# A change to a kernel

A Trainium2 kernel in raw Bass. Each change is traced through the code before it is run; then its result is given, and at the end why.

## The inputs

From the reference program:

~~~python
kernel_name = 'mk_gnn_preln_d1_gnn_r8_719f78'
~~~

The reference program's inputs, by name, type and shape:

~~~text
x: float32 [12500, 128]
src: int32 [212500]
dst: int32 [212500]
edge_attr_128: float32 [212500, 128]
edge_weight1: float32 [212500, 1]
L0_gnn_Wq: float32 [128, 128]
L0_gnn_bq: float32 [128]
L0_gnn_Wk: float32 [128, 128]
L0_gnn_bk: float32 [128]
L0_gnn_Wv: float32 [128, 128]
L0_gnn_bv: float32 [128]
L0_gnn_Wo: float32 [128, 128]
L0_gnn_bo: float32 [128]
L0_gnn_lam: float32 []
~~~

## The kernel

This version passes the check below. Parts that the changes do not touch are left out, as marked.

~~~python
import itertools
from contextlib import ExitStack
import concourse.bass as bass
from concourse import mybir
ALU = mybir.AluOpType
ACT = mybir.ActivationFunctionType
AX_X = mybir.AxisListType.X
F32 = mybir.dt.float32
I32 = mybir.dt.int32
BF16 = mybir.dt.bfloat16
P = 128
N, E, F = 12500, 212500, 128
H, D = 8, 16
SCALE = 1.0 / D ** 0.5
EPS = 1e-5
SLOPE = 0.1
NT = -(-N // P)
NPAD = P * NT
HALF = NT // 14
NSTEP = NT // HALF
NCH = -(-E // (P * P))
T = NCH * P
EPAD = P * T
SUP = 16
NSUP = P // SUP
GRP = 4
NG = SUP // GRP
QUAD = 4
RING = 2 * NG
RST = 4
A = 3
CH = A * H
W1 = P + 1
ROW = 3 * CH
BIG = 2.0 ** 100
NN = NT + 1
NCOL = NCH * NSUP
NQUAD = NCOL // QUAD
NGRP = NCOL * NG
LB = 11
NB = NN // LB
TINY = 2.0 ** -63
assert NCOL >= NN and NB * LB == NN and NB % 2 and NCOL % QUAD == 0 and SUP * H == P
def need(eng, sem, n):
    if not isinstance(n, int) or n > 0:
        eng.wait_ge(sem, n)
def gnn_kernel(nc, x, idx, dst_rows, dst_prev, dst_first, tile_first, ea, dist, wqvT, bqv, wkT, bk, woT, bo, lam,
               ident_in, iota_in, ramp_in, node_in, heads_in, out):
    q_tab = nc.dram_tensor("q_tab", (NPAD + P, F), F32, kind="Internal").ap()
    near_tab = nc.dram_tensor("near_tab", (NSUP, NCH, SUP, P), BF16, kind="Internal").ap()
    v_tab = nc.dram_tensor("v_tab", (NPAD, F), F32, kind="Internal").ap()
    pa_tab = nc.dram_tensor("pa_tab", (P, NCH, (A + 1) * W1), F32, kind="Internal").ap()
    state = nc.dram_tensor("state", (EPAD, ROW), F32, kind="Internal").ap()
# ... lines 54 to 58 left out
    with ExitStack() as ctx:
        def sb(name, shape, dt=F32):
            return ctx.enter_context(nc.sbuf_tensor(name, shape, dt))
        def sem(name):
            return ctx.enter_context(nc.semaphore(name))
# ... lines 64 to 84 left out
        def count(dve, m):
            dve.wait_ge(rows_in[m % 2], 16 * LB * (m // 2 + 1))
            need(dve, rows_used, m)
            nc.vector.tensor_tensor(le[:, :, :], rows_i[:, m % 2, :].rearrange("p (l i) -> p l i", i=P),
                                    nid[:, m * LB:(m + 1) * LB].unsqueeze(2).to_broadcast([P, LB, P]), ALU.is_le
                                    ).then_inc(le_ready, 1)
            dve.wait_ge(le_ready, m + 1)
            nc.vector.tensor_reduce(cnt[:, m * LB:(m + 1) * LB], le[:, :, :], AX_X, ALU.add).then_inc(rows_used, 1)
# ... lines 93 to 95 left out
def node_pass(nc, env):
# ... lines 97 to 104 left out
    NLOAD = 9
    PARTS = (range(0, HALF // 2 + 1), range(HALF // 2 + 1, HALF))
    with ExitStack() as ctx:
        def sb(name, shape, dt=F32):
            return ctx.enter_context(nc.sbuf_tensor(name, shape, dt))
        def psum(name, shape):
            return ctx.enter_context(nc.psum_tensor(name, shape, F32))
        def sem(name):
            return ctx.enter_context(nc.semaphore(name))
        xs = sb("xs", [P, NT, F])
# ... lines 115 to 123 left out
        hT_ps = psum("hT_ps", [P, 2, 8, P])
# ... lines 125 to 131 left out
        ones = sb("ones", [P, NN], BF16)
# ... lines 133 to 155 left out
        def by_chunk(tile):
            return tile.rearrange("p (c i) -> p c i", i=P)
# ... lines 158 to 194 left out
        def _(sp):
            def load(k, b):
                need(sp, stat_step, k - 1)
                sp.dma_start(xs[:, bass.ds(k * HALF, HALF), :].rearrange("p t f -> p (t f)"),
                             x_v[:, bass.ds(k * HALF * F, HALF * F)]).then_inc(x_in[b], 16)
            def store(k, b):
                sp.wait_ge(qv_copied, 2 * k + 2)
                sp.dma_start(q_v[:, bass.ds(k * HALF * F, HALF * F)], qs[:, b, :, :]).then_inc(q_out[b], 16)
                sp.dma_start(v_v[:, bass.ds(k * HALF * F, HALF * F)], vs[:, b, :, :]).then_inc(q_out[b], 16)
            sp.dma_start(first_i[:, :], dst_first.rearrange("o (p c) -> (o p) c", c=NCH)).then_inc(first_in, 16)
            sp.dma_start(ramp[:, :], env["ramp_in"].to_broadcast([P, P])).then_inc(first_in, 16)
            load(0, 0)
            sp.dma_start(dst_i[:, 0, :], dst_rows.rearrange("(p c) i -> p (c i)", p=P)).then_inc(dst_in, 16)
            load(1, 1)
            load(2, 0)
            load(3, 1)
            sp.dma_start(dst_i[:, 1, :], dst_prev).then_inc(prev_in, 16)
            sp.dma_start(dist_sb[:, :], env["dist"]).then_inc(dist_in, 16)
            load(4, 0)
            for q in range(QUAD):
                sp.dma_start(idx_sb[:, q, :], idx[q]).then_inc(idx_in[q], 16)
            sp.dma_start(bases[:, :], env["tile_first"]).then_inc(bases_in, 16)
            with sp.Fori(0, NSTEP // 2 - 3) as w:
                for b in range(2):
                    load(2 * w + 5 + b, 1 - b)
                    store(2 * w + b, b)
            load(NSTEP - 1, 1)
            for k in range(NSTEP - 6, NSTEP):
                store(k, k % 2)
            sp.wait_ge(zeros_ready, 1)
            sp.dma_start(q_tab[NPAD:NPAD + P, :], zeros[:, :]).then_inc(zeros_out, 16)
            sp.wait_ge(near_ready, 1)
            for a in range(NSUP):
                sp.dma_start(near_tab.rearrange("a c m i -> a m c i")[a], near[a * SUP:(a + 1) * SUP, :, :]
                             ).then_inc(near_out, 16)
            sp.wait_ge(pa_ready, 3)
            for a in range(A - 1):
                sp.dma_start(pa_tab[:, :, a * W1:(a + 1) * W1], pa[:, :, 0, :]).then_inc(pa_out, 16)
            sp.dma_start(pa_tab[:, :, (A - 1) * W1:], pa[:, :, :, :].rearrange("p c k i -> p c (k i)")
                         ).then_inc(pa_out, 16)
            sp.wait_ge(near_out, 16 * NSUP)
            sp.wait_ge(pa_out, 16 * A)
            sp.wait_ge(zeros_out, 16)
            for b in range(2):
                sp.wait_ge(q_out[b], 32 * (NSTEP // 2))
            sp.wait_ge(consts, 16 * NLOAD)
            sp.wait_ge(bases_in, 16)
        @block.scalar
        def _(act):
            act.dma_start(ident[:, :], env["ident_in"]).then_inc(consts, 16)
            act.dma_start(wqv_sb[:, :], env["wqvT"]).then_inc(consts, 16)
            act.dma_start(bqv_sb[:, :], env["bqv"].to_broadcast([P, 2 * F])).then_inc(consts, 16)
            act.dma_start(lam_sb[:, :], env["lam"].to_broadcast([P, 1])).then_inc(consts, 16)
            act.dma_start(nid[:, :], env["iota_in"]).then_inc(consts, 16)
            act.dma_start(wk_sb[:, :], env["wkT"]).then_inc(consts, 16)
            act.dma_start(bk_col[:, :], env["bk"]).then_inc(consts, 16)
            act.dma_start(heads[:, :, :].rearrange("p g m -> p (g m)"), env["heads_in"]).then_inc(consts, 16)
            act.dma_start(node_col[:, :], env["node_in"]).then_inc(consts, 16)
            def spread(k, b):
                act.wait_ge(mv_ready, k + 1)
                nc.scalar.activation(sd[:, bass.ds(k * HALF, HALF)], mv[:, b, :, 1], ACT.Sqrt,
                                     bias=eps_sb[:, 0:1]).then_inc(sd_ready, 1)
            def norm_relu(k, b):
                act.wait_ge(nmr_ready, k + 1)
                for j in range(HALF):
                    n = bass.ds(k * HALF + j, 1)
                    h = nc.scalar.activation(hb[:, b, j, :], xs[:, n, :].rearrange("p o f -> p (o f)"), ACT.Relu,
                                             bias=nmr[:, n], scale=rstd[:, n])
                h.then_inc(h_ready, 1)
            def copy_turned(k, b):
                act.wait_ge(hT_ready, k + 1)
                need(act, qv_ready, 2 * k - 2)
                nc.scalar.copy(hT[:, b, :, :], hT_ps[:, b, 0:HALF, :]).then_inc(hT_copied, 1)
            act.wait_ge(made, 1)
            spread(0, 0)
            spread(1, 1)
            norm_relu(0, 0)
            spread(2, 0)
            norm_relu(1, 1)
            copy_turned(0, 0)
            spread(3, 1)
            norm_relu(2, 0)
            with act.Fori(1, NSTEP // 2 - 1) as w:
                copy_turned(2 * w - 1, 1)
                spread(2 * w + 2, 0)
                norm_relu(2 * w + 1, 1)
                copy_turned(2 * w, 0)
                spread(2 * w + 3, 1)
                norm_relu(2 * w + 2, 0)
            copy_turned(NSTEP - 3, 1)
            norm_relu(NSTEP - 1, 1)
            copy_turned(NSTEP - 2, 0)
            copy_turned(NSTEP - 1, 1)
            act.wait_ge(clipped_ready, 1)
            nc.scalar.activation(clipped[:, :], clipped[:, :], ACT.Ln).then_inc(ln_ready, 1)
            act.wait_ge(ln_ready, 1)
            nc.scalar.activation(power[:, :], clipped[:, :], ACT.Exp, scale=lam_sb[:, 0:1]).then_inc(power_ready, 1)
        @block.tensor
        def _(pe):
            def turn(k, b):
                pe.wait_ge(h_ready, k + 1)
                need(pe, hT_copied, k - 1)
                for j in range(HALF):
                    t = nc.tensor.transpose(hT_ps[:, b, j, :], hb[:, b, j, :], ident[:, :])
                t.then_inc(hT_ready, 1)
            def project(k, b):
                pe.wait_ge(hT_copied, k + 1)
                for part, tiles in enumerate(PARTS):
                    need(pe, qv_copied, 2 * k - 1 + part)
                    for j in tiles:
                        m = nc.tensor.matmul(qv_ps[:, j, :], hT[:, b, j, :], wqv_sb[:, :], start=True, stop=True)
                    m.then_inc(qv_ready, 1)
            pe.wait_ge(marks_ready, 4)
            for c in range(NCH):
                nc.tensor.matmul(tiles_ps, at_row[:, c, :], under_col[:, c, :], start=c == 0, stop=False)
            for c in range(NCH):
                m = nc.tensor.matmul(tiles_ps, over_row[:, c, :], ones[:, :], start=False, stop=c == NCH - 1)
            m.then_inc(tiles_counted, 1)
            pe.wait_ge(consts, 16 * NLOAD)
            turn(0, 0)
            pe.wait_ge(tiles_ready, 2)
            turn(1, 1)
            project(0, 0)
            with pe.Fori(1, NSTEP // 2) as w:
                turn(2 * w, 0)
                project(2 * w - 1, 1)
                turn(2 * w + 1, 1)
                project(2 * w, 0)
            project(NSTEP - 1, 1)
        @block.gpsimd
        def _(pool):
            def batch(m):
                pool.wait_ge(tiles_ready, 2)
                need(pool, rows_used, m - 1)
                pool.sem_inc(pool_turns, 1)
                for j in range(LB):
                    pool.indirect_dma_start(out=rows_i[:, m % 2, j * P:(j + 1) * P], out_offset=None, in_=dst_rows,
                                            in_offset=bass.IndirectOffsetOnAxis(
                                                ap=tile_i[:, m * LB + j:m * LB + j + 1], axis=0)
                                            ).then_inc(rows_in[m % 2], 16)
            nc.gpsimd.memset(pa[:, :, 0, 0:1], -BIG).then_inc(pa_ready, 1)
            nc.gpsimd.memset(pa[:, :, 1, 0:1], 0.0).then_inc(pa_ready, 1)
            for m in range(NB):
                batch(m)
        @block.vector
        def _(dve):
            nc.vector.memset(eps_sb[:, :], EPS).then_inc(made, 1)
            nc.vector.memset(zeros[:, :], 0.0).then_inc(zeros_ready, 1)
            nc.vector.memset(ones[:, :], 1.0).then_inc(marks_ready, 1)
            def mark_tiles():
                part, row, col = (first_f[:, k, :] for k in range(3))
                def against(n, tile):
                    return ramp[:, 0:n].unsqueeze(1).to_broadcast([P, NCH, n]), tile.unsqueeze(2).to_broadcast([P, NCH, n])
                dve.wait_ge(first_in, 32)
                nc.vector.tensor_copy(part, first_i[:, :]).then_inc(first_step, 1)
                dve.wait_ge(first_step, 1)
                nc.vector.tensor_scalar(row, part, 1.0 / NT, 0.5 / NT - 0.5, ALU.mult, ALU.add).then_inc(first_step, 1)
                dve.wait_ge(first_step, 2)
                nc.vector.tensor_copy(first_i[:, :], row).then_inc(first_step, 1)
# ... lines 354 to 362 left out
            def take_tiles():
                dve.wait_ge(tiles_counted, 1)
                nc.vector.tensor_scalar(tile_f[:, :], tiles_ps, -1.0, 0.0, ALU.add, ALU.max).then_inc(tiles_ready, 1)
                dve.wait_ge(tiles_ready, 1)
                nc.vector.tensor_copy(tile_i[:, :], tile_f[:, :]).then_inc(tiles_ready, 1)
            def normalise(k, b):
                dve.wait_ge(sd_ready, k + 1)
                n = bass.ds(k * HALF, HALF)
                nc.vector.reciprocal(rstd[:, n], sd[:, n]).then_inc(rstd_ready, 1)
                dve.wait_ge(rstd_ready, k + 1)
                nc.vector.scalar_tensor_tensor(out=nmr[:, n], in0=mv[:, b, :, 0], scalar=-1.0, in1=rstd[:, n],
                                               op0=ALU.mult, op1=ALU.mult).then_inc(nmr_ready, 1)
            def node_stats(k, w, b):
                dve.wait_ge(x_in[b], 16 * (w + 1))
                for j in range(HALF):
                    s = nc.vector.bn_stats(stats[:, b, j, :],
                                           xs[:, bass.ds(k * HALF + j, 1), :].rearrange("p o f -> p (o f)"))
                s.then_inc(stat_step, 1)
                dve.wait_ge(stat_step, k + 1)
                need(dve, nmr_ready, k - 1)
                dve.sem_inc(dve_turns, 1)
                for j in range(HALF):
                    a = nc.vector.bn_aggr(mv[:, b, j, :], stats[:, b, j, :])
                a.then_inc(mv_ready, 1)
            def take_qv(k, w, b):
                need(dve, q_out[b], 32 * w)
                for part, tiles in enumerate(PARTS):
                    dve.wait_ge(qv_ready, 2 * k + 1 + part)
                    j0, j1 = tiles[0], tiles[-1] + 1
                    for o, c0 in ((qs, 0), (vs, F)):
                        c = nc.vector.tensor_tensor(o[:, b, j0:j1, :], qv_ps[:, j0:j1, c0:c0 + F],
                                                    bqv_sb[:, None, c0:c0 + F].to_broadcast([P, j1 - j0, F]),
                                                    ALU.add)
                    c.then_inc(qv_copied, 1)
            def pair(w, ahead):
                for b in range(2):
                    k = 2 * w + b
                    if ahead > b:
                        node_stats(k + 3, w + 1 + b, 1 - b)
                    if ahead >= b:
                        normalise(k + 2, b)
                    take_qv(k, w, b)
            def marks():
# ... lines 406 to 409 left out
                dve.wait_ge(step, 3)
                nc.vector.tensor_scalar(pen, by_chunk(same[:, :]), -1.0, BIG, ALU.add, ALU.mult).then_inc(step, 1)
                nc.vector.tensor_tensor(mine[:, :], dst_i[:, 0, :], nfirst[:, 1:2].to_broadcast([P, T]), ALU.is_equal
                                        ).then_inc(step, 1)
# ... lines 414 to 417 left out
                nc.vector.tensor_scalar(nfirst[:, 2:3], nfirst[:, 0:1], float(T), -1.0, ALU.is_equal, ALU.add
                                        ).then_inc(step, 1)
                nc.vector.tensor_scalar(nfirst[:, 3:4], nfirst[:, 0:1], -1.0, None, ALU.add).then_inc(step, 1)
                dve.wait_ge(step, 9)
                nc.vector.scalar_tensor_tensor(out=whole_pen[:, :], in0=nfirst[:, 2:3], scalar=BIG, in1=cont_pen[:, :],
                                               op0=ALU.mult, op1=ALU.add).then_inc(step, 1)
                nc.vector.tensor_copy(at_i[:, 0:1], nfirst[:, 3:4]).then_inc(step, 1)
                dve.wait_ge(step, 11)
                nc.vector.tensor_scalar(at_i[:, 1:2], at_i[:, 0:1], P - 1, None, ALU.bitwise_and).then_inc(step, 1)
                dve.wait_ge(step, 12)
                nc.vector.tensor_copy(at_f[:, 0:1], at_i[:, 1:2]).then_inc(step, 1)
                dve.wait_ge(step, 13)
                nc.vector.tensor_tensor(at_f[:, 1:2], nfirst[:, 3:4], at_f[:, 0:1], ALU.subtract).then_inc(step, 1)
                nc.vector.scalar_tensor_tensor(out=at_f[:, 2:3], in0=at_f[:, 0:1], scalar=float(SUP),
                                               in1=nid[:, NCOL:NCOL + 1], op0=ALU.mult, op1=ALU.add).then_inc(step, 1)
                dve.wait_ge(step, 15)
                nc.vector.scalar_tensor_tensor(out=at_f[:, 0:1], in0=at_f[:, 1:2], scalar=float(P), in1=at_f[:, 2:3],
                                               op0=ALU.mult, op1=ALU.add).then_inc(step, 1)
                dve.wait_ge(step, 16)
                nc.vector.tensor_copy(fix_i[:, :], at_f[:, 0:1]).then_inc(step, 1)
                dve.wait_ge(dist_in, 16)
                nc.vector.tensor_scalar(clipped[:, :], dist_sb[:, :], TINY, None, ALU.max).then_inc(clipped_ready, 1)
                nc.vector.tensor_scalar(keep[:, :], dist_sb[:, :], TINY, lam0[:, 0:1], ALU.is_ge, ALU.max
                                        ).then_inc(step, 1)
# ... lines 442 to 451 left out
            dve.wait_ge(consts, 16 * NLOAD)
            nc.vector.tensor_scalar(lam0[:, :], lam_sb[:, :], 0.0, None, ALU.is_le).then_inc(step, 1)
            pair(0, 2)
            for w in range(1, NSTEP // 2):
# ... lines 456 to 460 left out
            dve.wait_ge(power_ready, 1)
            nc.vector.tensor_tensor(att, by_chunk(power[:, :]), by_chunk(keep[:, :]), ALU.mult).then_inc(pa_ready, 1)
            count(dve, NB - 3)
def edge_pass(nc, env):
# ... lines 465 to 471 left out
    with ExitStack() as ctx:
        def sb(name, shape, dt=F32):
            return ctx.enter_context(nc.sbuf_tensor(name, shape, dt))
        def psum(name, shape):
            return ctx.enter_context(nc.psum_tensor(name, shape, F32))
        def sem(name):
            return ctx.enter_context(nc.semaphore(name))
# ... lines 479 to 498 left out
        def part_of(at, k, n):
            return flat[:, at:at + k * n].rearrange("p (k n) -> p k n", k=k)
# ... lines 501 to 563 left out
        def over_units(eng, unit):
            for q in range(QUAD):
                unit(0, q)
            with eng.Fori(1, NQUAD - 1) as h:
                for q in range(QUAD):
                    unit(h, q)
            for q in range(QUAD):
                unit(NQUAD - 1, q)
        def exists(h, q, m):
            return not (isinstance(h, int) and not 0 <= NG * (QUAD * h + q) + m < NGRP)
        def slot(q, m):
            return (NG * q + m) % RING, (NG * q + m) // RING
        def scanned(h, q):
            return None if isinstance(h, int) and QUAD * h + q < 1 else QUAD * h + q - 1
        @block.sync
        def _(sp):
            def unit(h, q):
                u = QUAD * h + q
                if not isinstance(h, int) or h > 0:
                    sp.wait_ge(qs_turned, NG * (u - QUAD + 1))
                    sp.dma_start(idx_sb[:, q, :], idx[bass.ds(u, 1), :, :].rearrange("a p n -> (a p) n")
                                 ).then_inc(idx_in[q], 16)
                need(sp, onehot_ready, NG * (u - QUAD + 1))
                sp.dma_start(near_sb[:, q, :, :].rearrange("p m i -> p (m i)"),
                             near_tab[bass.ds(u % NSUP, 1), bass.ds(u // NSUP, 1), :, :].rearrange(
                                 "a c m i -> (a c) (m i)").to_broadcast([P, SUP * P])).then_inc(near_in[q], 16)
                need(sp, k_ready, NG * (u - QUAD + 1))
                sp.dma_start(ea_sb[:, q, :], ea[bass.ds(u, 1), :, :].rearrange("a p n -> (a p) n")
                             ).then_inc(ea_in[q], 16)
                for g in range(NG):
                    r, _ = slot(q, g)
                    _, base = nc.values_load_multi_w_load_instructions(
                        bases[0:1, bass.ds(u * SUP + g * GRP, GRP)], engines=(mybir.EngineType.SP,),
                        min_val=0, max_val=N, skip_runtime_bounds_check_because="dst is a node's number")
                    need(sp, qd_ready, NG * u + g - RING + 1)
                    for j in range(GRP):
                        sp.dma_start(window[:, r, j, :], q_tab[bass.ds(base[j], P), :]).then_inc(window_in[r], 16)
                need(sp, weighted_ready, u - QUAD + 1)
                sp.dma_start(pa_sb[:, q, :, :].rearrange("p k i -> p (k i)"),
                             pa_tab[bass.ds(u % NSUP * SUP, SUP), bass.ds(u // NSUP, 1), :].to_broadcast(
                                 [SUP, H, (A + 1) * W1])).then_inc(pa_in[q], 16)
            over_units(sp, unit)
            for b in range(2):
                sp.wait_ge(rows_out[b], 16 * (NCOL // 2))
            sp.dma_start(ends_rows[:, :, :].rearrange("p k c -> p (k c)"), state_u[NCOL - NSUP:NCOL, P - 1, :, :]
                         ).then_inc(ends_in, 16)
            sp.wait_ge(ends_in, 16)
        @block.gpsimd
        def _(pool):
            def unit(h, q):
                u = QUAD * h + q
                pool.wait_ge(idx_in[q], 16 * (h + 1))
                for g in range(NG):
                    r, _ = slot(q, g)
                    need(pool, qs_turned, NG * u + g - RING + 1)
                    pool.sem_inc(pool_turns, 1)
                    for j in range(GRP):
                        pool.indirect_dma_start(
                            out=qsrc[:, r, j, :], out_offset=None, in_=q_tab,
                            in_offset=bass.IndirectOffsetOnAxis(
                                ap=idx_sb[:, q, g * GRP + j:g * GRP + j + 1], axis=0)
                        ).then_inc(q_in[r], 16)
            over_units(pool, unit)
            for b in range(2):
                pool.wait_ge(rows_out[b], 16 * (NCOL // 2))
            pool.indirect_dma_start(out=fix[:, :, :].rearrange("p k c -> p (k c)"), out_offset=None, in_=state,
                                    in_offset=bass.IndirectOffsetOnAxis(ap=fix_i[:, 0:1], axis=0)
                                    ).then_inc(fix_in, 16)
            pool.wait_ge(fixed_ready, 1)
            pool.indirect_dma_start(out=state, out_offset=bass.IndirectOffsetOnAxis(ap=fix_i[:, 0:1], axis=0),
                                    in_=fixed[:, :, :].rearrange("p k c -> p (k c)"), in_offset=None
                                    ).then_inc(fix_out, 16)
            pool.wait_ge(fix_out, 16)
        @block.tensor
        def _(pe):
            def sums_of_heads(h, q, m):
                n = NG * (QUAD * h + q) + m
                g = m % NG
                pe.wait_ge(prods_ready, n + 1)
                if g == 0:
                    need(pe, logits_used, QUAD * h + q + m // NG)
                for j in range(GRP):
                    t = nc.tensor.matmul(lg_ps[2 * SUP * j:2 * SUP * (j + 1), :, 1:W1], heads[:, g, :],
                                         prod[:, m % 2, :, j * P:(j + 1) * P], start=g == 0, stop=g == NG - 1)
                t.then_inc(heads_summed, 1)
            def keys(h, q, m):
                n = NG * (QUAD * h + q) + m
                p, g = (q + m // NG) % QUAD, m % NG
                if g == 0:
                    pe.wait_ge(ea_in[p], 16 * (h + (q + m // NG) // QUAD + 1))
                need(pe, kd_ready, n - 1)
                nc.tensor.matmul(k_ps[:, m % 2, :], wk_sb[:, :], ea_sb[:, p, g * GRP * P:(g + 1) * GRP * P],
                                 start=True, stop=True).then_inc(k_ready, 1)
            def pick(h, q, m):
                n = NG * (QUAD * h + q) + m
                r, w = slot(q, m)
                pe.wait_ge(window_in[r], 16 * GRP * (2 * h + w + 1))
                need(pe, qd_copied, n)
                pe.wait_ge(onehot_ready, n + 1)
                for j in range(GRP):
                    at = slice(j * P, (j + 1) * P)
                    t = nc.tensor.matmul(qd_ps[:, at], window[:, r, j, :], onehot[:, m % 2, at], start=True, stop=True)
                t.then_inc(qd_ready, 1)
            def turn(h, q, m):
                n = NG * (QUAD * h + q) + m
                r, w = slot(q, m)
                need(pe, prods_ready, n - 1)
                pe.wait_ge(q_in[r], 16 * GRP * (2 * h + w + 1))
                for j in range(GRP):
                    t = nc.tensor.transpose(qs_ps[:, m % 2, j * P:(j + 1) * P], qsrc[:, r, j, :], ident[:, :])
                t.then_inc(qs_turned, 1)
            def turn_sums(v, b, k):
                if k == 0:
                    pe.wait_ge(max_copied, v + 1)
                else:
                    pe.wait_ge(sums_ready, v + 1)
                need(pe, rows_ready, 3 * v + k)
                for a in range(A):
                    t = nc.tensor.transpose(t_ps[:, a * P:(a + 1) * P], sums[:, b, k, a, 1:W1],
                                            ident[:, :])
                t.then_inc(sums_turned, 1)
            def unit(h, q):
                v = scanned(h, q)
                for g in range(NG):
                    if exists(h, q, g + 1):
                        turn(h, q, g + 1)
                    if g < 3 and v is not None and (not isinstance(v, int) or v > 0):
                        turn_sums(v - 1, q % 2, g)
                    if exists(h, q, g + 1):
                        pick(h, q, g + 1)
                        keys(h, q, g + 1)
                    if exists(h, q, g - 1):
                        sums_of_heads(h, q, g - 1)
# ... lines 697 to 717 left out
        def _(act):
            def take_k(h, q, m):
                n = NG * (QUAD * h + q) + m
                act.wait_ge(k_ready, n + 1)
                need(act, prods_ready, n - 1)
                nc.scalar.activation(kq[:, m % 2, 0, :], k_ps[:, m % 2, :], ACT.Identity, bias=bk_col[:, 0:1]
                                     ).then_inc(k_copied, 1)
            def take_qd(h, q, m):
                n = NG * (QUAD * h + q) + m
                act.wait_ge(qd_ready, n + 1)
                nc.scalar.copy(kq[:, m % 2, 1, :], qd_ps[:, :]).then_inc(qd_copied, 1)
            def seed(v):
                act.wait_ge(heads_summed, NG * (v + 1))
                need(act, held_ready, v - 1)
                nc.scalar.copy(lg_ps[:, :, 0], held[:, bass.ds(v % NSUP, 1), 0, :].rearrange("p s a -> p (s a)"))
                need(act, sums_ready, v)
                nc.scalar.copy(terms[:, 0:2, :, 0], held[:, bass.ds(v % NSUP, 1), 1:3, :].rearrange(
                    "p s k a -> p (s k) a")).then_inc(terms_ready, 1)
            def take_max(v, b):
                act.wait_ge(max_ready, v + 1)
                nc.scalar.copy(sums[:, b, 0, :, :], max_ps[:, :, :]).then_inc(max_copied, 1)
            def exps(v):
                act.wait_ge(diffs_ready, v + 1)
                nc.scalar.activation(terms[:, 0, :, 1:W1], diffs[:, 1, :, 1:W1], ACT.Exp, scale=SCALE)
                nc.scalar.activation(max_ps[:, :, :], diffs[:, 0, :, :], ACT.Exp, scale=SCALE).then_inc(exps_ready, 1)
            def take_rows(v, b, k):
                act.wait_ge(sums_turned, 3 * v + k + 1)
                if k == 0:
                    need(act, rows_out[b], 16 * (v // 2))
                nc.scalar.copy(rows[:, b, :, k * CH:(k + 1) * CH].rearrange("p r (a h) -> p a r h", a=A),
                               t_ps[:, 0:A * P].rearrange("p (a r h) -> p a r h", a=A, h=H)
                               ).then_inc(rows_ready, 1)
            def hold(v, b):
                nc.scalar.copy(held[:, bass.ds(v % NSUP, 1), :, :].rearrange("p s k a -> p (s k) a"),
                               sums[:, b, :, :, P]).then_inc(held_ready, 1)
            def store(v, b):
                act.wait_ge(rows_ready, 3 * (v + 1))
                act.dma_start(state_u[bass.ds(v, 1), :, :, :].rearrange("u p r k -> (u p) (r k)"),
                              rows[:, b, :, :].rearrange("p r k -> p (r k)")).then_inc(rows_out[b], 16)
            def finish_unit(v, b):
                take_rows(v, b, 2)
                hold(v, b)
                store(v, b)
# ... lines 761 to 796 left out
        def _(dve):
# ... lines 798 to 800 left out
            def pick_mask(h, q, m):
                n = NG * (QUAD * h + q) + m
                p, g = (q + m // NG) % QUAD, m % NG
                if g == 0:
                    dve.wait_ge(near_in[p], 16 * (h + (q + m // NG) // QUAD + 1))
                need(dve, qd_ready, n - 1)
                nc.vector.tensor_scalar(onehot[:, m % 2, :].rearrange("p (j i) -> p j i", j=GRP),
                                        near_sb[:, p, :, :].rearrange("p (j g) i -> p g j i", g=NG)[:, g, :, :],
                                        node_col[:, 0:1], None, ALU.is_equal, ALU.add, accum_out=picked[:, m % 2:m % 2 + 1]
                                        ).then_inc(onehot_ready, 1)
            def products(h, q, g):
                n = NG * (QUAD * h + q) + g
                dve.wait_ge(k_copied, n + 1)
                dve.wait_ge(qd_copied, n + 1)
                need(dve, heads_summed, n - 1)
                nc.vector.scalar_tensor_tensor(out=prod[:, g % 2, 2, :], in0=k_ps[:, g % 2, :], scalar=bk_col[:, 0:1],
                                               in1=kq[:, g % 2, 1, :], op0=ALU.add, op1=ALU.mult
                                               ).then_inc(kd_ready, 1)
                dve.wait_ge(qs_turned, n + 1)
                nc.vector.tensor_tensor(prod[:, g % 2, 0:2, :],
                                        qs_ps[:, g % 2, :].unsqueeze(1).to_broadcast([P, 2, GRP * P]),
                                        kq[:, g % 2, :, :], ALU.mult).then_inc(prods_ready, 1)
            def running_max(v, p, n, b):
                dve.wait_ge(terms_ready, v + 1)
# ... lines 825 to 840 left out
            def running_sums(v, p, b):
                dve.wait_ge(exps_ready, v + 1)
                nc.vector.tensor_tensor(terms[:, 1, :, 1:W1], terms[:, 0, :, 1:W1],
                                        pa_sb[:, p, A, 1:W1].unsqueeze(1).to_broadcast([P, A, P]), ALU.mult
                                        ).then_inc(weighted_ready, 1)
                dve.wait_ge(weighted_ready, v + 1)
                for k in (1, 2):
                    s = nc.vector.tensor_tensor_scan(sums[:, b, k, :, :].rearrange("p a i -> p (a i)"),
                                                     max_ps[:, :, :].rearrange("p a i -> p (a i)"),
                                                     terms[:, k - 1, :, :].rearrange("p a i -> p (a i)"), 0.0,
                                                     ALU.mult, ALU.add)
                s.then_inc(sums_ready, 1)
            def unit(h, q):
                v = scanned(h, q)
                p, n = (q - 1) % QUAD, h + (q + QUAD - 1) // QUAD
                for g in range(NG):
                    products(h, q, g)
                    if exists(h, q, g + 2):
                        pick_mask(h, q, g + 2)
                    if g == 0 and v is not None:
                        running_max(v, p, n, 1 - q % 2)
                    if g == 3 and v is not None:
                        running_sums(v, p, 1 - q % 2)
# ... lines 864 to 895 left out
            def join_fix():
                dve.wait_ge(join_step, 6)
                dve.wait_ge(fix_in, 16)
                nc.vector.tensor_tensor(best[:, :], carry[:, 0, :], fix[:, 0, :], ALU.max).then_inc(join_step, 1)
                dve.wait_ge(join_step, 7)
                nc.vector.tensor_tensor(cdiff[:, 0, :], carry[:, 0, :], best[:, :], ALU.subtract)
# ... lines 902 to 904 left out
                for k in range(2):
                    nc.vector.tensor_tensor(part[:, k, 0, :], carry[:, 1 + k, :], cfac[:, 0, :], ALU.mult)
                    m = nc.vector.tensor_tensor(part[:, k, 1, :], fix[:, 1 + k, :], cfac[:, 1, :], ALU.mult)
                m.then_inc(join_step, 1)
                dve.wait_ge(join_step, 8)
# ... lines 910 to 912 left out
            def place(m0, m1):
# ... lines 914 to 916 left out
                dve.wait_ge(step, 1)
                nc.vector.tensor_scalar(at, last_f[:, m0 + 1:m1 + 1], -1.0, 0.0, ALU.add, ALU.max
                                        ).then_inc(edge_step, 1)
                dve.wait_ge(edge_step, 1)
                nc.vector.tensor_copy(e_i, at).then_inc(edge_step, 1)
                dve.wait_ge(edge_step, 2)
                nc.vector.tensor_scalar(low_i, e_i, P - 1, None, ALU.bitwise_and).then_inc(edge_step, 1)
                dve.wait_ge(edge_step, 3)
                nc.vector.tensor_copy(low, low_i).then_inc(edge_step, 1)
                dve.wait_ge(edge_step, 4)
                nc.vector.tensor_tensor(tile, at, low, ALU.subtract).then_inc(edge_step, 1)
                dve.wait_ge(edge_step, 5)
                nc.vector.tensor_scalar(row, tile, 1.0 / (P * NCH), 0.5 / NCH - 0.5, ALU.mult, ALU.add
                                        ).then_inc(edge_step, 1)
                dve.wait_ge(edge_step, 6)
# ... lines 932 to 934 left out
                dve.wait_ge(edge_step, 8)
                nc.vector.scalar_tensor_tensor(out=left, in0=row, scalar=-float(T), in1=tile, op0=ALU.mult, op1=ALU.add
                                               ).then_inc(edge_step, 1)
                dve.wait_ge(edge_step, 9)
                nc.vector.tensor_scalar(over, left, float(T), None, ALU.is_ge).then_inc(edge_step, 1)
                dve.wait_ge(edge_step, 10)
                nc.vector.tensor_tensor(row, row, over, ALU.add).then_inc(edge_step, 1)
                nc.vector.scalar_tensor_tensor(out=left, in0=over, scalar=-float(T), in1=left, op0=ALU.mult,
                                               op1=ALU.add).then_inc(edge_step, 1)
                dve.wait_ge(edge_step, 12)
                nc.vector.tensor_copy(row_i, row).then_inc(edge_step, 1)
                dve.wait_ge(edge_step, 13)
                nc.vector.tensor_scalar(four_i, row_i, SUP - 1, None, ALU.bitwise_and).then_inc(edge_step, 1)
                dve.wait_ge(edge_step, 14)
                nc.vector.tensor_copy(four, four_i).then_inc(edge_step, 1)
                dve.wait_ge(edge_step, 15)
                nc.vector.tensor_tensor(sofar, left, row, ALU.add).then_inc(edge_step, 1)
                dve.wait_ge(edge_step, 16)
                nc.vector.tensor_tensor(sofar, sofar, four, ALU.subtract).then_inc(edge_step, 1)
                dve.wait_ge(edge_step, 17)
                nc.vector.scalar_tensor_tensor(out=four, in0=low, scalar=float(SUP), in1=four, op0=ALU.mult,
                                               op1=ALU.add).then_inc(edge_step, 1)
                dve.wait_ge(edge_step, 18)
                nc.vector.scalar_tensor_tensor(out=at, in0=sofar, scalar=float(P), in1=four, op0=ALU.mult, op1=ALU.add
                                               ).then_inc(edge_step, 1)
                dve.wait_ge(edge_step, 19)
                nc.vector.tensor_copy(last_i[:, m0 + 1:m1 + 1], at).then_inc(edge_step, 1)
            for m in range(NB - 2, NB):
                count(dve, m)
            dve.wait_ge(env["rows_used"], NB)
            nc.vector.scalar_tensor_tensor(out=last_f[:, :], in0=tile_f[:, :], scalar=float(P), in1=cnt[:, :],
                                           op0=ALU.mult, op1=ALU.add).then_inc(step, 1)
            dve.wait_ge(step, 1)
            nc.vector.tensor_tensor(has[:, :], last_f[:, 1:NN], last_f[:, 0:NT], ALU.is_gt)
            place(0, NT)
            pick_mask(0, 0, 0)
            pick_mask(0, 0, 1)
            over_units(dve, unit)
            running_max(NCOL - 1, QUAD - 1, NQUAD, 1)
            running_sums(NCOL - 1, QUAD - 1, 1)
            nc.vector.tensor_copy(pens[:, 0, :], whole_pen[:, 0:1].to_broadcast([P, CH])).then_inc(pens_ready, 1)
            nc.vector.tensor_copy(pens[:, 1, :], cont_pen[:, 0:1].to_broadcast([P, CH])).then_inc(pens_ready, 1)
            nc.vector.memset(open_[:, 0, 0:1], -BIG)
            nc.vector.memset(open_[:, 1:3, 0:1], 0.0)
            dve.wait_ge(heads_summed, NGRP)
            join_ends()
            join_fix()
def out_pass(nc, env):
    ident, last_i, has, state, x_v, v_v, out_v = (env[k] for k in (
        "ident", "last_i", "has", "state", "x_v", "v_v", "out_v"))
    with ExitStack() as ctx:
        def sb(name, shape, dt=F32):
            return ctx.enter_context(nc.sbuf_tensor(name, shape, dt))
        def psum(name, shape):
            return ctx.enter_context(nc.psum_tensor(name, shape, F32))
        def sem(name):
            return ctx.enter_context(nc.semaphore(name))
        wo_sb = sb("wo_sb", [P, F])
        bo_sb = sb("bo_sb", [P, F])
        xs = sb("xs2", [P, RST, HALF, F])
        vs = sb("vs2", [P, RST, HALF, F])
        st = sb("st", [P, RST, HALF, 3, CH])
        rden = sb("rden", [P, HALF, CH])
        ratio = sb("ratio", [P, HALF, CH])
        score = sb("score", [P, HALF, H])
        score_m = sb("score_m", [P, HALF, H])
        hv = sb("hv", [P, 2, HALF, F])
        hvT = sb("hvT", [P, 2, HALF, P])
        z = sb("z", [P, HALF, F])
        y = sb("y", [P, HALF, F])
        res = sb("res", [P, 2, HALF, F])
        hT_ps = psum("hT_ps2", [P, 2, 8, P])
        z_ps = psum("z_ps", [P, 2, 8, P])
        wo_in = sem("wo_in")
        in_sem = [sem(f"in{r}") for r in range(RST)]
        pool_turns = sem("pool_turns2")
        st_in = [sem(f"st_in{r}") for r in range(RST)]
        step = [sem(f"node_step{i}") for i in range(4)]
        hv_ready = sem("hv_ready")
        hvT_ready = sem("hvT_ready")
        hvT_copied = sem("hvT_copied")
        z_ready = sem("z_ready")
        z_step = sem("z_step")
        y_step = sem("y_step")
        res_ready = sem("res_ready")
        res_out = [sem("res_out0"), sem("res_out1")]
        block = ctx.enter_context(nc.Block())
        @block.sync
        def _(sp):
            sp.dma_start(wo_sb[:, :], env["woT"]).then_inc(wo_in, 16)
            sp.dma_start(bo_sb[:, :], env["bo"].to_broadcast([P, F])).then_inc(wo_in, 16)
            for k in range(NSTEP):
                r = k % RST
                need(sp, res_ready, k - RST + 1)
                sp.dma_start(vs[:, r, :, :], v_v[:, k * HALF * F:(k + 1) * HALF * F]).then_inc(in_sem[r], 16)
                sp.dma_start(xs[:, r, :, :], x_v[:, k * HALF * F:(k + 1) * HALF * F]).then_inc(in_sem[r], 16)
        @block.gpsimd
        def _(pool):
            for k in range(NSTEP):
                need(pool, step[1], k - RST + 1)
                pool.sem_inc(pool_turns, 1)
                for j in range(HALF):
                    at = k * HALF + j + 1
                    pool.indirect_dma_start(out=st[:, k % RST, j, :, :].rearrange("p k c -> p (k c)"), out_offset=None,
                                            in_=state,
                                            in_offset=bass.IndirectOffsetOnAxis(ap=last_i[:, at:at + 1], axis=0)
                                            ).then_inc(st_in[k % RST], 16)
        @block.tensor
        def _(pe):
            def turn(k, b):
                pe.wait_ge(hv_ready, k + 1)
                for j in range(HALF):
                    t = nc.tensor.transpose(hT_ps[:, b, j, :], hv[:, b, j, :], ident[:, :])
                t.then_inc(hvT_ready, 1)
            def project(k, b):
                pe.wait_ge(hvT_copied, k + 1)
                need(pe, z_step, k - 1)
                for j in range(HALF):
                    m = nc.tensor.matmul(z_ps[:, b, j, :], hvT[:, b, j, :], wo_sb[:, :], start=True, stop=True)
                m.then_inc(z_ready, 1)
            pe.wait_ge(wo_in, 32)
            turn(0, 0)
            project(0, 0)
            turn(1, 1)
            project(1, 1)
            with pe.Fori(1, NSTEP // 2) as w:
                for b in range(2):
                    turn(2 * w + b, b)
                    project(2 * w + b, b)
        @block.scalar
        def _(act):
            def copy(k, b):
                act.wait_ge(hvT_ready, k + 1)
                nc.scalar.copy(hvT[:, b, :, :], hT_ps[:, b, 0:HALF, :]).then_inc(hvT_copied, 1)
            def store(k, b):
                act.wait_ge(res_ready, k + 1)
                act.dma_start(out_v[:, bass.ds(k * HALF * F, HALF * F)], res[:, b, :, :]).then_inc(res_out[b], 16)
            copy(0, 0)
            copy(1, 1)
            store(0, 0)
            with act.Fori(1, NSTEP // 2) as w:
                copy(2 * w, 0)
                store(2 * w - 1, 1)
                copy(2 * w + 1, 1)
                store(2 * w, 0)
            store(NSTEP - 1, 1)
            for b in range(2):
                act.wait_ge(res_out[b], 16 * (NSTEP // 2))
        @block.vector
        def _(dve):
            def scores(k, w, b):
                r = k % RST
                dve.wait_ge(st_in[r], 16 * HALF * (k // RST + 1))
                nc.vector.reciprocal(rden[:, :, :], st[:, r, :, 1, :]).then_inc(step[0], 1)
                dve.wait_ge(step[0], k + 1)
                nc.vector.tensor_tensor(ratio[:, :, :], st[:, r, :, 2, :], rden[:, :, :], ALU.mult
                                        ).then_inc(step[1], 1)
                dve.wait_ge(step[1], k + 1)
                nc.vector.tensor_reduce(score[:, :, :], ratio[:, :, :].rearrange("p t (a h) -> p t h a", a=3), AX_X,
                                        ALU.add).then_inc(step[2], 1)
                dve.wait_ge(step[2], k + 1)
                nc.vector.tensor_tensor(score_m[:, :, :], score[:, :, :],
                                        has[:, bass.ds(k * HALF, HALF)].unsqueeze(2).to_broadcast([P, HALF, H]),
                                        ALU.mult).then_inc(step[3], 1)
                dve.wait_ge(step[3], k + 1)
                need(dve, hvT_ready, k - 1)
                dve.wait_ge(in_sem[r], 32 * (k // RST + 1))
                nc.vector.tensor_tensor(hv[:, b, :, :].rearrange("p t (h d) -> p (t h) d", h=H),
                                        vs[:, r, :, :].rearrange("p t (h d) -> p (t h) d", h=H),
                                        score_m[:, :, :].rearrange("p t h -> p (t h)").unsqueeze(2).to_broadcast(
                                            [P, HALF * H, D]),
                                        ALU.mult).then_inc(hv_ready, 1)
            def finish(k, w, b):
                dve.wait_ge(z_ready, k + 1)
                nc.vector.tensor_tensor(z[:, :, :], z_ps[:, b, 0:HALF, :],
                                        bo_sb[:, None, :].to_broadcast([P, HALF, F]), ALU.add).then_inc(z_step, 1)
                dve.wait_ge(z_step, k + 1)
                nc.vector.scalar_tensor_tensor(out=y[:, :, :], in0=z[:, :, :], scalar=SLOPE, in1=z[:, :, :],
                                               op0=ALU.mult, op1=ALU.max).then_inc(y_step, 1)
                dve.wait_ge(y_step, k + 1)
                need(dve, res_out[b], 16 * w)
                nc.vector.tensor_tensor(res[:, b, :, :], y[:, :, :], xs[:, k % RST, :, :], ALU.add).then_inc(res_ready, 1)
            dve.wait_ge(wo_in, 32)
            for k in range(NSTEP):
                scores(k, k // 2, k % 2)
                if k > 1:
                    finish(k - 2, (k - 2) // 2, k % 2)
            for k in range(NSTEP - 2, NSTEP):
                finish(k, k // 2, k % 2)
def kernel(**inputs):
    import ml_dtypes
    import numpy as np
    import concourse.bacc as bacc
    from concourse.bass_utils import run_bass_kernel_spmd
    def padded(a, rows, value):
        tail = np.full((rows - a.shape[0],) + a.shape[1:], value, a.dtype)
        return np.concatenate([a, tail])
    g = {k: np.asarray(v) for k, v in inputs.items()}
    src = padded(g["src"], EPAD, 0)
    dst = padded(g["dst"], EPAD, N)
    before = np.concatenate([np.full(1, -1, dst.dtype), dst[:-1]])
    at = np.arange(P)
    def by_unit(a):
        return a.reshape((NSUP, GRP, NG, NCH, P) + a.shape[1:])
    ea = by_unit(padded(g["edge_attr_128"], EPAD, 0)).transpose(3, 0, 5, 2, 1, 4)
    arrays = {
        "x": padded(g["x"], NPAD, 0),
        "idx": by_unit(src).transpose(3, 0, 4, 2, 1).reshape(NCOL, P, SUP),
        "dst_rows": dst.reshape(P * NCH, P),
        "dst_prev": before.reshape(P, T),
        "dst_first": dst[::P].reshape(1, T),
        "tile_first": by_unit(dst)[..., 0].transpose(3, 0, 2, 1).reshape(1, T),
        "ea": ea.reshape(NCH * NSUP, F, SUP * P),
        "dist": padded(g["edge_weight1"], EPAD, 1).reshape(P, T),
        "wqvT": np.concatenate([g["L0_gnn_Wq"].T, g["L0_gnn_Wv"].T], axis=1),
        "bqv": np.concatenate([g["L0_gnn_bq"], g["L0_gnn_bv"]]).reshape(1, 2 * F),
        "wkT": g["L0_gnn_Wk"].T,
        "bk": g["L0_gnn_bk"].reshape(F, 1),
        "woT": g["L0_gnn_Wo"].T,
        "bo": g["L0_gnn_bo"].reshape(1, F),
        "lam": g["L0_gnn_lam"].reshape(1, 1),
        "ident": np.eye(P, dtype=np.float32),
        "iota": np.concatenate([np.arange(P)[:, None] * NT + np.arange(-1, NCOL - 1)[None, :],
                                (at // SUP * P * SUP + at % SUP)[:, None]], axis=1).astype(np.float32),
        "ramp": at.astype(np.float32).reshape(1, P),
        "node": at.astype(np.float32).reshape(P, 1),
        "heads": (at[:, None, None] // D + H * np.arange(NG)[None, :, None] == np.arange(2 * SUP)).astype(
            np.float32).reshape(P, NG * 2 * SUP),
    }
    nc = bacc.Bacc("TRN2", target_bir_lowering=False, num_devices=1)
    feeds, args = {}, []
    for name, a in arrays.items():
        a = np.ascontiguousarray(a)
        feeds[f"in_{name}"] = a
        args.append(nc.dram_tensor(f"in_{name}", a.shape, mybir.dt.from_np(a.dtype), kind="ExternalInput").ap())
    args.append(nc.dram_tensor("out_0", (NPAD, F), F32, kind="ExternalOutput").ap())
# ... lines 1171 to 1174 left out
~~~

## The check

Each version is built for the chip and then run in the instruction-level simulator with its race detector on. The run must end, and the outputs must be finite and agree with the reference within bounds. A version can fail by a data race, a semaphore race, a deadlock, NaN or inf, wrong values, a read of memory that it has not written, or a refusal by the build. The simulator fills memory that was never written with NaN and refuses most reads of bytes that still belong to an earlier tile.

## Change 1, to the kernel above

~~~diff
--- before.py
+++ after.py
@@ -990,21 +990,21 @@
         def sem(name):
             return ctx.enter_context(nc.semaphore(name))
         wo_sb = sb("wo_sb", [P, F])
-        bo_sb = sb("bo_sb", [P, F])
+        bo_sb = sb("bo_sb", [1, GRP, F])
+        ones = sb("ones2", [1, P])
         xs = sb("xs2", [P, RST, HALF, F])
         vs = sb("vs2", [P, RST, HALF, F])
         st = sb("st", [P, RST, HALF, 3, CH])
         rden = sb("rden", [P, HALF, CH])
         ratio = sb("ratio", [P, HALF, CH])
         score = sb("score", [P, HALF, H])
-        score_m = sb("score_m", [P, HALF, H])
         hv = sb("hv", [P, 2, HALF, F])
         hvT = sb("hvT", [P, 2, HALF, P])
-        z = sb("z", [P, HALF, F])
-        y = sb("y", [P, HALF, F])
+        z = sb("z", [P, 2, HALF, F])
         res = sb("res", [P, 2, HALF, F])
         hT_ps = psum("hT_ps2", [P, 2, 8, P])
         z_ps = psum("z_ps", [P, 2, 8, P])
+        score_m = hT_ps[:, :, HALF, 0:HALF * H].rearrange("p b (t h) -> p b t h", h=H)
         wo_in = sem("wo_in")
         in_sem = [sem(f"in{r}") for r in range(RST)]
         pool_turns = sem("pool_turns2")
@@ -1014,7 +1014,8 @@
         hvT_ready = sem("hvT_ready")
         hvT_copied = sem("hvT_copied")
         z_ready = sem("z_ready")
-        z_step = sem("z_step")
+        z_copied = sem("z_copied")
+        ones_set = sem("ones_set")
         y_step = sem("y_step")
         res_ready = sem("res_ready")
         res_out = [sem("res_out0"), sem("res_out1")]
@@ -1022,7 +1023,8 @@
         @block.sync
         def _(sp):
             sp.dma_start(wo_sb[:, :], env["woT"]).then_inc(wo_in, 16)
-            sp.dma_start(bo_sb[:, :], env["bo"].to_broadcast([P, F])).then_inc(wo_in, 16)
+            for j in range(GRP):
+                sp.dma_start(bo_sb[:, j, :], env["bo"]).then_inc(wo_in, 16)
             for k in range(NSTEP):
                 r = k % RST
                 need(sp, res_ready, k - RST + 1)
@@ -1048,11 +1050,16 @@
                 t.then_inc(hvT_ready, 1)
             def project(k, b):
                 pe.wait_ge(hvT_copied, k + 1)
-                need(pe, z_step, k - 1)
+                need(pe, res_ready, k - 1)
+                for j in range(0, HALF, GRP):
+                    n = min(GRP, HALF - j)
+                    nc.tensor.matmul(z_ps[:, b, j:j + n, :], ones[:, :], bo_sb[:, 0:n, :], start=True, stop=False)
                 for j in range(HALF):
-                    m = nc.tensor.matmul(z_ps[:, b, j, :], hvT[:, b, j, :], wo_sb[:, :], start=True, stop=True)
+                    m = nc.tensor.matmul(z_ps[:, b, j, :], hvT[:, b, j, :], wo_sb[:, :], start=False,
+                                         stop=j in (GRP - 1, HALF - 1))
                 m.then_inc(z_ready, 1)
-            pe.wait_ge(wo_in, 32)
+            pe.wait_ge(wo_in, 16 * (1 + GRP))
+            pe.wait_ge(ones_set, 1)
             turn(0, 0)
             project(0, 0)
             turn(1, 1)
@@ -1069,14 +1076,22 @@
             def store(k, b):
                 act.wait_ge(res_ready, k + 1)
                 act.dma_start(out_v[:, bass.ds(k * HALF * F, HALF * F)], res[:, b, :, :]).then_inc(res_out[b], 16)
+            def take_z(k, b):
+                act.wait_ge(z_ready, k + 1)
+                need(act, res_ready, k - 1)
+                nc.scalar.copy(z[:, b, :, :], z_ps[:, b, 0:HALF, :]).then_inc(z_copied, 1)
             copy(0, 0)
             copy(1, 1)
-            store(0, 0)
+            take_z(0, 0)
             with act.Fori(1, NSTEP // 2) as w:
                 copy(2 * w, 0)
+                take_z(2 * w - 1, 1)
+                store(2 * w - 2, 0)
+                copy(2 * w + 1, 1)
+                take_z(2 * w, 0)
                 store(2 * w - 1, 1)
-                copy(2 * w + 1, 1)
-                store(2 * w, 0)
+            take_z(NSTEP - 1, 1)
+            store(NSTEP - 2, 0)
             store(NSTEP - 1, 1)
             for b in range(2):
                 act.wait_ge(res_out[b], 16 * (NSTEP // 2))
@@ -1093,28 +1108,25 @@
                 nc.vector.tensor_reduce(score[:, :, :], ratio[:, :, :].rearrange("p t (a h) -> p t h a", a=3), AX_X,
                                         ALU.add).then_inc(step[2], 1)
                 dve.wait_ge(step[2], k + 1)
-                nc.vector.tensor_tensor(score_m[:, :, :], score[:, :, :],
+                need(dve, hvT_copied, k - 1)
+                nc.vector.tensor_tensor(score_m[:, b, :, :], score[:, :, :],
                                         has[:, bass.ds(k * HALF, HALF)].unsqueeze(2).to_broadcast([P, HALF, H]),
                                         ALU.mult).then_inc(step[3], 1)
                 dve.wait_ge(step[3], k + 1)
-                need(dve, hvT_ready, k - 1)
                 dve.wait_ge(in_sem[r], 32 * (k // RST + 1))
                 nc.vector.tensor_tensor(hv[:, b, :, :].rearrange("p t (h d) -> p (t h) d", h=H),
                                         vs[:, r, :, :].rearrange("p t (h d) -> p (t h) d", h=H),
-                                        score_m[:, :, :].rearrange("p t h -> p (t h)").unsqueeze(2).to_broadcast(
+                                        score_m[:, b, :, :].rearrange("p t h -> p (t h)").unsqueeze(2).to_broadcast(
                                             [P, HALF * H, D]),
                                         ALU.mult).then_inc(hv_ready, 1)
             def finish(k, w, b):
-                dve.wait_ge(z_ready, k + 1)
-                nc.vector.tensor_tensor(z[:, :, :], z_ps[:, b, 0:HALF, :],
-                                        bo_sb[:, None, :].to_broadcast([P, HALF, F]), ALU.add).then_inc(z_step, 1)
-                dve.wait_ge(z_step, k + 1)
-                nc.vector.scalar_tensor_tensor(out=y[:, :, :], in0=z[:, :, :], scalar=SLOPE, in1=z[:, :, :],
-                                               op0=ALU.mult, op1=ALU.max).then_inc(y_step, 1)
+                dve.wait_ge(z_copied, k + 1)
+                nc.vector.scalar_tensor_tensor(out=z_ps[:, b, 0:HALF, :], in0=z_ps[:, b, 0:HALF, :], scalar=SLOPE,
+                                               in1=z[:, b, :, :], op0=ALU.mult, op1=ALU.max).then_inc(y_step, 1)
                 dve.wait_ge(y_step, k + 1)
                 need(dve, res_out[b], 16 * w)
-                nc.vector.tensor_tensor(res[:, b, :, :], y[:, :, :], xs[:, k % RST, :, :], ALU.add).then_inc(res_ready, 1)
-            dve.wait_ge(wo_in, 32)
+                nc.vector.tensor_tensor(res[:, b, :, :], z_ps[:, b, 0:HALF, :], xs[:, k % RST, :, :], ALU.add).then_inc(res_ready, 1)
+            nc.vector.memset(ones[:, :], 1.0).then_inc(ones_set, 1)
             for k in range(NSTEP):
                 scores(k, k // 2, k % 2)
                 if k > 1:
~~~

### Trace

1. Hunks in order.
 - Allocations: `bo_sb` becomes `[1, GRP, F]`; `ones` `[1, P]` is new; SBUF `score_m` and `y` go; `z` becomes `[P, 2, HALF, F]`; `score_m` becomes a view of `hT_ps[:, :, HALF, 0:HALF * H]`.
 - Semaphores: `z_step` goes; `z_copied` and `ones_set` arrive.
 - Sync: four loads of `bo`, one per `j`, on `wo_in`.
 - Tensor: `project` waits on `res_ready`, adds two bias matmuls and accumulates seven more; the start waits change.
 - Scalar: `take_z` is added and the stores move later.
 - Vector: `score_m` gets index `b` and a `hvT_copied` wait; `finish` works in `z_ps`; `ones` is set and the `wo_in` wait goes.

2. Constants. NT = 98, HALF = 7, NSTEP = 14, GRP = 4. `hT_ps` is 2 × 8 × 128 × 4 = 8192 bytes, four banks; `z_ps` takes the other four. For b = 0, slots 0-3 of either tensor are its bank 0 and slots 4-7 its bank 1; b = 1 has banks 2 and 3. `score_m` has 56 fp32 at the start of slot 7, so it lies in `hT_ps` bank 1 or 3. `hT_ps[:, b, 0:HALF, :]` stops at slot 6, so the bytes are disjoint while the bank is shared. SBUF changes by +1536 for `bo_sb`, +512 for `ones`, -224 for `score_m` and nothing for `z` plus `y`; that growth is small.

3. Can VectorE meet TensorE or ScalarE in the shared `hT_ps` bank? `score_m(k, b)` is written after `need(dve, hvT_copied, k - 1)`. For k = 2 the value 1 means copy(0,0) ended, and that copy waited on `hvT_ready` 1, so turn(0,0) also ended. For k = 0 and 1 nothing in this pass has touched the bank. The read of `score_m` is in the `hv` op, which increments `hv_ready`; turn(k,b) waits `hv_ready, k + 1`, and copy(k,b) follows that turn. At k = 7 the wait is 6, so copy(5,1) ended; at k = 13 it is 12, so copy(11,1) ended. Intervening turn(k-1) uses the other pair of banks. The bank stays exclusive.

4. The removed `need(dve, hvT_ready, k - 1)` protected `hv[:, b]` from turn(k-2). `hvT_copied >= k - 1` implies that turn has ended, and the wait precedes the `hv` write. Read after write on `score_m` is covered by `dve.wait_ge(step[3], k + 1)`.

5. Bias accumulation. For j = 0, n = 4: `z_ps[:, b, 0:4, :]` is 512 columns, one whole bank. For j = 4, n = min(4, 3) = 3: slots 4-6, the next bank. K is 1 on both operands (`ones` `[1, 128]`, `bo_sb` `[1, n, 128]`), and the output is 128 partitions. Would a later start wipe a partial sum? Each bias matmul is the only `start=True` in its bank, and all seven projections use `start=False`. The Trainium skill's PSUM page says a matmul without the first flag adds where the bit is set and overwrites where it is clear. The bias matmul sets the bits of slots 0-3 and 4-6, so each projection adds onto the bias. `stop` at j = 3 and j = 6 closes the last write of each bank; that page says the last flag has no effect on the hardware.

6. Who writes the new operands? `ones` is written by the VectorE memset that increments `ones_set`, and PE waits for 1. `wo_in` gets one increment for `wo_sb` and four for `bo_sb`, 80 in all; PE waits `16 * (1 + GRP)` = 80, the complete total. `env["bo"]` has shape (1, 128), matching `bo_sb[:, j, :]`. VectorE no longer reads `bo_sb`, so its dropped wait protected nothing that remains.

7. `z_ps[b]` lifetime. project(k,b) increments `z_ready` on its last matmul; take_z(k,b) waits k+1, reads, and increments `z_copied`; finish(k) waits `z_copied, k + 1`, rewrites `z_ps`, waits `y_step`, then reads it and increments `res_ready`. project(k+2,b) waits `res_ready >= k + 1`. For project(2,0) that is 1, meaning finish(0) ended. The neighbouring step works on the other two banks, so no two engines share one. The next step's `start=True` overwrites whatever VectorE left.

8. Operand legality. The leaky step has in0 in PSUM, in1 = `z` in SBUF, and an fp32 output in PSUM. The final add has `z_ps` and SBUF `xs`. The `hv` product has SBUF `vs` and PSUM `score_m`. Each has one PSUM tensor input, which the skill's PSUM page permits. The in-place form reads and writes the same element. The value is max(0.1·z, z) as before, with the bias already in z.

9. `z[b]` reuse: take_z(k) waits `res_ready >= k - 1`, so finish(k-2) has read it. In the Fori, k = 2w-1 at w = 1 makes this a wait for 0, which is met at once; `copy_turned(1, 1)` computes 2·1-2 = 0 the same way.

10. `hvT[b]`: copy(k,b) overwrites what project(k-2,b) reads. copy(k) waits for turn(k), issued after project(k-2) on PE; the skill's tensor page says matmuls complete in program order. Turning over `hT_ps[b]` at k is behind project(k-2)'s own `hvT_copied` wait.

11. ScalarE coverage: copies 0, 1, then 2w and 2w+1 for w = 1..6, reaching 13. take_z: 0, then 2w-1 and 2w up to 12, then 13. Stores: 2w-2 and 2w-1 give 0..11, then 12 and 13. Buffers follow parity, and each `res_out` ends at 112 = 16·7.

12. Does the new order close a cycle? First trips: scores 0 and 1 need no feedback; PE runs turn 0, project 0, turn 1, project 1; ACT runs copy 0, copy 1, take_z 0. scores(2) needs copy 0; finish(0) needs take_z 0. ACT then does copy 2 (scores 2), take_z 1 (project 1), store 0 (finish 0). scores(3) needs copy 1; finish(1) needs take_z 1. project(2) needs finish(0), turn(3) needs scores(3), then come copy 3 and take_z 2. finish(2) also needs `res_out[0]` 16 from store 0, which ACT issued before take_z 2.

13. Middle: finish(7) needs take_z(7), behind store(5) (finish 5) and copy(8) (scores 8). VectorE runs scores(9) before finish(7), and scores(9) needs copy(7), which precedes take_z(6). turn(8) sits behind project(7), which needs finish(5). The `res_out[1]` wait of 48 is met by stores 1, 3 and 5. All dependencies point backwards. Last: finish(12) needs take_z(12), after copy(13) in w = 6; project(13) needs finish(11); take_z(13) follows; finish(12) needs store(10), issued earlier in w = 6, and finish(13) needs store(11), issued before take_z(13). It drains.

14. The xs and vs refills at k still wait `res_ready >= k - 3`, thus finish(k-4), which ends after the `hv` read of that slot. Each changed semaphore has one incrementing engine with ordered thresholds, apart from `wo_in`, which is awaited in full.

15. Weighing: no fault was found. The riskiest access is `score_m` placed in a bank that TensorE writes and ScalarE reads; `need(dve, hvT_copied, k - 1)` together with `pe.wait_ge(hv_ready, k + 1)` closes it. The remaining doubt is how the simulator treats slots 0-2, closed by a stop on slot 3. The forecast is that the version should pass.

Verdict before the run: it passes the check (chance of passing: 88 in 100).

### Result

The version passed the check. It also gave the right result on a Trainium2 chip.

## Why change 1 passed

A near version failed with a data race:

~~~text
PsumBankConflict: PSUM bank conflict (core 0): DVE WRITE(hT_ps2) and the earlier Activation READ(hT_ps2) both use PSUM bank 1, partitions 0-31, and nothing orders them: the earlier instruction is Activation instruction #2012 and engine DVE is only synchronized with Activation instructions through #2011.
Prior Instruction I-7199 : ACT TensorCopy wait:S[hvT_ready]>=1 out=[dt.float32@hvT_set:[[1792, 128], [1, 896]]] in=[dt.float32@hT_ps2_set:[[2048, 128], [1, 896]]]  update:S[hvT_copied]++1
[cut]
~~~

From that version to this one:

~~~diff
--- before.py
+++ after.py
@@ -1109,5 +1109,5 @@
                                         ALU.add).then_inc(step[2], 1)
                 dve.wait_ge(step[2], k + 1)
-                need(dve, hvT_ready, k - 1)
+                need(dve, hvT_copied, k - 1)
                 nc.vector.tensor_tensor(score_m[:, b, :, :], score[:, :, :],
                                         has[:, bass.ds(k * HALF, HALF)].unsqueeze(2).to_broadcast([P, HALF, H]),
~~~

The riskiest edit puts `score_m` in `hT_ps[:, :, HALF, 0:HALF * H]`. Slot 7 is outside what `copy` reads (`0:HALF`), but it shares a PSUM bank with slots 4 to 6. The deciding rule is the PSUM skill page's, and the message repeats it: two engines must be ordered per bank and 32-partition quadrant, even on disjoint bytes.

Before VectorE writes `score_m` for k, `need(dve, hvT_copied, k - 1)` shows that copy(k-2), the last ScalarE read of that bank pair, has finished. That copy itself waited for turn(k-2). Afterwards turn(k) waits on `hv_ready`, incremented by the instruction that reads `score_m`.

The near version waited on `hvT_ready` instead. At k = 2 the value 1 shows only that turn(0, 0) ended. ScalarE's copy(0, 0), printed with `wait:S[hvT_ready]>=1`, could still be reading. The message names that ACT read of `hT_ps2` and a DVE write to `hT_ps2` in bank 1, with DVE synchronized only through #2011 while the read is #2012. The message does not print the DVE instruction; it is likely the `score_m` write at k = 2. The near version on a chip: not run. The skill page says such overlaps raise `PSUM_COLLISION`.

In the kernel before the change `score_m` was in SBUF, so no such bank was shared.

The trace in hindsight. Step 3 decided it: it treated the bank, not the bytes, as the thing to order, and followed `hvT_copied` to copy(k-2). Its values recount correctly: waits of 1, 6 and 12 at k = 2, 7 and 13 prove copies 0, 5 and 11. Steps 5, 7, 12 and 13 also hold. 

Step 15 leaves a doubt about slots 0-2, "closed by a stop on slot 3". No printed line or skill page shows that for the simulator, so this was a guess. The pass settles that the simulator accepts those reads. For the chip, the skill page already said the last flag has no observable effect, and the chip run gave the right result.

To carry over. When a VectorE scratch buffer moves into unused columns of a PSUM bank that ScalarE reads, check that its write waits on the semaphore the ScalarE read increments, rather than on the one that started that read.
